# A change to a kernel

A Trainium2 kernel in raw Bass. Each change is traced through the code before it is run; then its result is given, and at the end why.

## The inputs

From the reference program:

~~~python
kernel_name = 'mk_early_fusion_d1_tok_img768_r4_259458'
~~~

The reference program's inputs, by name, type and shape:

~~~text
x: float32 [8, 3, 224, 224]
txt: float32 [8, 128, 192]
L0_tok_w: float32 [192, 768]
L0_tok_b: float32 [192]
L0_tok_cls_token: float32 [1, 1, 192]
L0_tok_pos_embedding: float32 [1, 730, 192]
L0_attn_W1: float32 [192, 384]
L0_attn_b1: float32 [384]
L0_attn_W2: float32 [192, 384]
L0_attn_b2: float32 [384]
L0_attn_conv_w: float32 [384, 1, 4]
L0_attn_conv_b: float32 [384]
L0_attn_Wf: float32 [384, 192]
L0_attn_bf: float32 [192]
L0_attn_A: float32 [384, 16]
L0_attn_WB: float32 [384, 16]
L0_attn_bB: float32 [16]
L0_attn_WC: float32 [384, 16]
L0_attn_bC: float32 [16]
L0_attn_WD: float32 [384, 384]
L0_attn_bD: float32 [384]
L0_attn_Dvec: float32 [384]
L0_ffn_phi: float32 [192, 64, 1]
L0_ffn_scale: float32 [1]
L0_ffn_w1: float32 [64, 192, 768]
L0_ffn_b1: float32 [64, 768]
L0_ffn_w2: float32 [64, 768, 192]
L0_ffn_b2: float32 [64, 192]
~~~

## The kernel

This version passes the check below. Parts that the changes do not touch are left out, as marked.

~~~python
from contextlib import ExitStack
import concourse.bass as bass
from concourse import mybir
F32 = mybir.dt.float32
F32R = mybir.dt.float32r
ALU = mybir.AluOpType
ACT = mybir.ActivationFunctionType
AX = mybir.AxisListType
B = 8
P = 128
D = 192
HALF = D // 2
HID = 384
CT = HID // P
TAPS = 4
GRID = 27
NPATCH = GRID * GRID
NIMG = NPATCH + 1
NTXT = 128
SEQ = NIMG + NTXT
BLOCKS = (GRID + 1) * GRID
CH = 3
TILES = 7
TOK = TILES * P
LASTP = NPATCH - 5 * P
CLS = 5 * P + LASTP
TXT0 = 6 * P
SPLIT = 430
LSPLIT = TOK // 2
EXP = 64
FF = 768
KJ = FF // P
GROUP = 8
NG = EXP // GROUP
PAIRS = GROUP // 2
# ... lines 36 to 41 stand in the diff
SEG = ((0, NIMG), (TXT0, TOK))
def now(x):
    return x() if callable(x) else x
def build(nc, xp, txt, wt, tb, cls, pos, w1, w2, chan, wf, bf, phi, scale, ew1, eb1, ew2, eb2, out):
    with ExitStack() as ctx:
# ... lines 47 to 50 left out
        H = sb("H", [P, B, TILES, D])
        CTt = sb("CTt", [P, B, TOK])
        XT = sb("XT", [P, 2, B, EXP])
        RC = sb("RC", [P, B, TILES])
        ident = sb("ident", [P, P])
# ... lines 56 to 63 stand in the diff
            def take(name, shape, dt=F32):
                size = 4
                for n in shape[1:]:
                    size *= n
                t = nc.alloc_sbuf_tensor_at(name, shape, dt, offset=at[0])
                at[0] += (size + 31) // 32 * 32
# ... lines 70 to 72 left out
        one = arena()
        X = one("X", [P, CH, BLOCKS])
        Wt = one("Wt", [P, CH, 2, D])
        PB = one("PB", [P, 6, D])
        W12 = one("W12", [HALF, 2, 2 * HID])
        CHAN = one("CHAN", [P, CT, TAPS + 3])
        Wf = one("Wf", [P, CT, D])
        BF = one("BF", [P, D])
        PHI = one("PHI", [HALF, 2, EXP])
        PHN = one("PHN", [HALF, 2, 2 * EXP])
# ... lines 83 to 85 left out
        XN = one("XN", [P, TILES, D])
        XN2 = one("XN2", [P, TILES, D])
        XNT = one("XNT", [HALF, 2, SEQ])
        CB, TBb = XN[:, 0, :], XN[:, 1, :]
        ones = XNT[:, 0, 0:HALF]
# ... lines 91 to 97 stand in the diff
        CS = one("CS", [P, TILES, EXP])
        CE = one("CE", [P, TILES, 2 * EXP])
        XS = one("XS", [EXP, 4 * EXP])
        st1 = one("st1", [P, TILES, 6])
# ... lines 102 to 105 left out
        st2 = one("st2", [P, TILES, 6])
# ... lines 107 to 117 left out
        es = one("es", [P, 2])
        esum = one("esum", [P, 1])
        erec = one("erec", [P, 1])
# ... lines 121 to 127 stand in the diff
        HB = two("HB", [P, KJ * EXP])
        HG = two("HG", [P, KJ * EXP])
        HH = two("HH", [P, KJ, GROUP, 2, B], F32R)
# ... lines 131 to 145 stand in the diff
        in_x = sem("in_x")
        pos_ready, cls_ready, zeroed, id_ready, a_pad = (sem(n) for n in ("pos_ready", "cls_ready", "zeroed", "id_ready", "a_pad"))
        phi_sq, phi_sum, phi_root, phi_clip, phi_rec, phi_sc, phi_ready = (sem("phi" + n) for n in "abcdefg")
        emb_done, emb_used = sem("emb_done"), sem("emb_used")
        stats1, mean1, var1, root1, rstd1, norm1 = (sem(n) for n in ("stats1", "mean1", "var1", "root1", "rstd1", "norm1"))
        stats2, mean2, var2, root2, len2, norm2 = (sem(n) for n in ("stats2", "mean2", "var2", "root2", "len2", "norm2"))
        xnt_ready, x2t_ready = sem("xnt_ready"), sem("x2t_ready")
        w_done, w_used, a_ready, g_ready = sem("w_done"), sem("w_used"), sem("a_ready"), sem("g_ready")
        tap_done, conv_done, silu_done, ag_ready = sem("tap_done"), sem("conv_done"), sem("silu_done"), sem("ag_ready")
        bf_added, wf_done, wf_used = sem("bf_added"), sem("wf_done"), sem("wf_used")
        xb_done = [sem("xb_done0"), sem("xb_done1")]
        xb_used = [sem("xb_used0"), sem("xb_used1")]
        le_ready, max_ready, exp_done, pad_done, rec_done, d_ready = (sem(n) for n in ("le_ready", "max_ready", "exp_done", "pad_done", "rec_done", "d_ready"))
# ... lines 159 to 170 stand in the diff
        def hold(eng, held):
            eng.sem_inc(held, 1)
        def load_w1(sp, s, e0):
            dst = stage(s).rearrange("p (k h) -> p k h", k=3)
            sp.dma_start(dst[:, 0:2, :], ew1[bass.ds(e0, 2), 0:P, :].rearrange("e d h -> d e h")).then_inc(staged[s], 16)
            sp.dma_start(dst[0:64, 2, :], ew1[bass.ds(e0, 1), P:D, :].rearrange("e d h -> (e d) h")).then_inc(staged[s], 16)
            sp.dma_start(dst[64:P, 2, :], ew1[bass.ds(e0 + 1, 1), P:D, :].rearrange("e d h -> (e d) h")).then_inc(staged[s], 16)
        def load_w2(sp, s, e0):
            dst = stage(s).rearrange("p (c e n) -> p c e n", c=3, e=2)
            src = ew2[bass.ds(e0, 2), :, :].rearrange("e (p c j) d -> p c e (j d)", c=3, j=2)
            for c in range(3):
                sp.dma_start(dst[:, c, :, :], src[:, c, :, :]).then_inc(staged[s], 16)
        with nc.Block() as block:
            @block.sync
            def _(sp):
                n_const = [0]
                def const(dst, src):
                    sp.dma_start(dst, src).then_inc(in_const, 16)
# ... lines 189 to 195 stand in the diff
                sp.dma_start(PB[:, 0:5, :], pos[1:1 + 5 * P, :].rearrange("(t p) d -> p t d", p=P)).then_inc(in_pos, 16)
                sp.dma_start(PB[0:LASTP, 5, :], pos[1 + 5 * P:NIMG, :]).then_inc(in_pos, 16)
                sp.dma_start(PB[LASTP:LASTP + 1, 5, :], pos[0:1, :]).then_inc(in_pos, 16)
                sp.dma_start(TBb[:, :], tb.unsqueeze(0).broadcast_to([P, D])).then_inc(in_pos, 16)
                sp.dma_start(CB[0:LASTP, :], tb.unsqueeze(0).broadcast_to([LASTP, D])).then_inc(in_pos, 16)
                sp.dma_start(CB[LASTP:LASTP + 1, :], cls).then_inc(in_pos, 16)
# ... lines 202 to 205 left out
                const(Wf[:, :, :], wf.rearrange("(c p) d -> p c d", p=P))
                const(BF[:, :], bf.unsqueeze(0).broadcast_to([P, D]))
                const(PHI[:, :, :], phi.rearrange("(s q) n o -> q s (n o)", s=2))
                const(SC[:, :], scale.unsqueeze(0).broadcast_to([HALF, 1]))
                const(b1T[:, :, :], eb1)
                const(b2e[:, :], eb2)
# ... lines 212 to 218 stand in the diff
            N_CONST = 11 * 16
            @block.gpsimd
            def _(pool):
                nc.gpsimd.memset(H[:, :, 5, :], 0.0).then_inc(zeroed, 1)
                nc.gpsimd.memset(ident[:, :], 0.0).then_inc(id_ready, 1)
                nc.gpsimd.memset(A[:, :, 0:TAPS - 1], 0.0).then_inc(a_pad, 1)
                nc.gpsimd.memset(AG[:, :, CLS + 1:TXT0], 0.0).then_inc(a_pad, 1)
                pool.wait_ge(id_ready, 1)
                nc.gpsimd.affine_select(out=ident[:, :], in_=ident[:, :], compare_op=ALU.not_equal, fill=1.0,
                                        base=0, pattern=[[-1, P]], channel_multiplier=1).then_inc(id_ready, 1)
                nc.gpsimd.memset(ones[:, :], 1.0).then_inc(id_ready, 1)
                pool.wait_ge(in_const, N_CONST)
                def add_bf(b):
                    pool.wait_ge(norm1, b * TILES + TILES)
                    h = H[:, bass.ds(b, 1), :, :].rearrange("p o t d -> p (o t) d")
                    nc.gpsimd.tensor_tensor(h, h, BF[:, :].unsqueeze(1).broadcast_to([P, TILES, D]), ALU.add).then_inc(bf_added, 1)
                def gate(b):
                    wait(pool, pad_done, b * 1)
                    for c in range(CT):
# ... lines 238 to 276 stand in the diff
                                at = s * 256 + (t % 2) * P
                                mm = nc.tensor.transpose(bank(X_BANK + j)[0:HALF, at:at + P], src[:, t, s * HALF:(s + 1) * HALF], ident[:, :])
                        mm.then_inc(xb_done[j], 1)
                def mixer_in(b, first, last):
                    pe.wait_ge(xnt_ready, b * 5 + 5)
                    for i in range(first, last):
                        c, half = i // 2, i % 2
                        lo, hi = (0, SPLIT) if half == 0 else (SPLIT, SEQ)
                        wait(pe, w_used, b * 12 + (i - 1))
                        for s in range(2):
                            mm = nc.tensor.matmul(bank(W_BANK + i % 2)[:, 0:hi - lo], W12[:, s, c * P:(c + 1) * P], XNT[:, s, lo:hi],
                                                  start=(s == 0), stop=(s == 1))
                        mm.then_inc(w_done, 1)
# ... lines 290 to 337 stand in the diff
                for s in range(2):
# ... lines 339 to 376 stand in the diff
                        elif q == 2:
                            nc.scalar.activation(XNT[:, :, 513:NIMG], src[:, :, 0:P + LASTP], ACT.Identity).then_inc(xnt_ready, 1)
                            nc.scalar.activation(XNT[:, :, 0:1], src[:, :, P + LASTP:P + LASTP + 1], ACT.Identity).then_inc(xnt_ready, 1)
                        else:
# ... lines 381 to 390 stand in the diff
                        nc.scalar.activation(A[:, c, TAPS - 1 + lo:TAPS - 1 + hi], bank(W_BANK + i % 2)[:, 0:hi - lo], ACT.Identity,
# ... lines 392 to 399 stand in the diff
                    for c in range(CT):
                        bias = CHAN[:, c, TAPS + 2:TAPS + 3]
                        act.wait_ge(w_done, b * 12 + (6 + 2 * c + 1))
                        src = bank(W_BANK)
                        nc.scalar.activation(AG[:, c, CLS:CLS + 1], src[:, 0:1], ACT.Silu, bias=bias)
                        nc.scalar.activation(AG[:, c, 0:SPLIT - 1], src[:, 1:SPLIT], ACT.Silu, bias=bias).then_inc(w_used, 1)
                        act.wait_ge(w_done, b * 12 + (6 + 2 * c + 2))
                        src = bank(W_BANK + 1)
                        nc.scalar.activation(AG[:, c, SPLIT - 1:NPATCH], src[:, 0:NIMG - SPLIT], ACT.Silu, bias=bias)
# ... lines 409 to 449 stand in the diff
                act.wait_ge(in_const, N_CONST)
                act.wait_ge(phi_sum, 1)
                nc.scalar.activation(pn[:, :], bank(W_BANK)[0:HALF, 0:EXP], ACT.Sqrt).then_inc(phi_root, 1)
# ... lines 453 to 489 stand in the diff
                        nc.vector.bn_aggr(mv1[:, t, :], st1[:, t, :]).then_inc(mean1, 1)
                    dve.wait_ge(mean1, b * TILES + TILES)
                    nc.vector.tensor_scalar(ve1[:, :], mv1[:, :, 1], EPS_LN, None, ALU.add).then_inc(var1, 1)
                    dve.wait_ge(root1, b + 1)
                    nc.vector.reciprocal(rs1[:, :], sd1[:, :]).then_inc(rstd1, 1)
                    dve.wait_ge(rstd1, b + 1)
                    for t in range(TILES):
                        nc.vector.tensor_scalar(XN[:, t, :], row(b, t), mv1[:, t, 0:1], rs1[:, t:t + 1], ALU.subtract, ALU.mult).then_inc(norm1, 1)
# ... lines 498 to 522 stand in the diff
                        nc.vector.bn_aggr(mv2[:, t, :], st2[:, t, :]).then_inc(mean2, 1)
                    dve.wait_ge(mean2, b * TILES + TILES)
                    nc.vector.tensor_scalar(ve2[:, 0, :], mv2[:, :, 1], EPS_LN, None, ALU.add).then_inc(var2, 1)
                    nc.vector.tensor_scalar(ve2[:, 1, :], mv2[:, :, 1], float(D), None, ALU.mult).then_inc(var2, 1)
                    dve.wait_ge(root2, b + 1)
                    nc.vector.reciprocal(rs2[:, :], sd2[:, 0, :]).then_inc(len2, 1)
                    dve.wait_ge(len2, b * 5 + 1)
                    nc.vector.tensor_tensor(nr2[:, :], sd2[:, 1, :], rs2[:, :], ALU.mult).then_inc(len2, 1)
                    dve.wait_ge(len2, b * 5 + 2)
                    nc.vector.tensor_scalar(nq2[:, :], nr2[:, :], EPS_L2, None, ALU.max).then_inc(len2, 1)
                    dve.wait_ge(len2, b * 5 + 3)
# ... lines 534 to 579 stand in the diff
                dve.wait_ge(in_const, N_CONST)
                nc.vector.tensor_tensor(PSQ[:, :, :], PHI[:, :, :], PHI[:, :, :], ALU.mult).then_inc(phi_sq, 1)
# ... lines 582 to 588 left out
                for s in range(2):
                    nc.vector.tensor_tensor(PHN[:, s, :].rearrange("p (r n) -> p r n", r=2), PHI[:, s, :].unsqueeze(1).broadcast_to([HALF, 2, EXP]),
                                            pr[:, :].unsqueeze(1).broadcast_to([HALF, 2, EXP]), ALU.mult).then_inc(phi_ready, 1)
                dve.wait_ge(pos_ready, 2)
                dve.wait_ge(in_cls, 16)
                norm_in(0)
# ... lines 595 to 616 stand in the diff
        ys_ready, sel_ready = sem("ys_ready"), sem("sel_ready")
        ys_sent = [sem(f"ys_sent{p}") for p in range(PAIRS)]
        yb_ready, o_done, o_ready, stored = sem("yb_ready"), sem("o_done"), sem("o_ready"), sem("stored")
        def unit_w1(g, p):
            return p if isinstance(g, int) and g == 0 else g * 8 + (2 * p - 4)
# ... lines 622 to 631 left out
        with nc.Block() as block:
            @block.sync
            def _(sp):
                def load(g, p, second):
                    k = unit_w2(g, p) if second else unit_w1(g, p)
                    wait(sp, w_spent, k * 3 - 21)
                    if second:
# ... lines 639 to 644 stand in the diff
                with sp.Fori(2, NG) as g:
                    for p in range(PAIRS):
                        load(g, p, False)
                        load(g, p, True)
                for p in range(PAIRS):
# ... lines 650 to 887 left out
~~~

## The check

Each version is built for the chip and then run in the instruction-level simulator with its race detector on. The run must end, and the outputs must be finite and agree with the reference within bounds. A version can fail by a data race, a semaphore race, a deadlock, NaN or inf, wrong values, a read of memory that it has not written, or a refusal by the build. The simulator fills memory that was never written with NaN and refuses most reads of bytes that still belong to an earlier tile.

## Change 1, to the kernel above

~~~diff
--- before.py
+++ after.py
@@ -36,6 +36,7 @@
 UNIT = 3 * FF
 CHUNK = UNIT // 3
 SLOTS = 8
+EARLY = 3
 HIS = 6
 EPS_LN = 1e-5
 EPS_L2 = 1e-12
@@ -56,8 +57,8 @@
         b1T = sb("b1T", [P, EXP, KJ])
         b2e = sb("b2e", [EXP, D])
         stage_lo_at = (now(nc.sbuf_base) + 31) // 32 * 32
-        stage_lo = nc.alloc_sbuf_tensor_at("stage_lo", [P, 4, UNIT], F32, offset=stage_lo_at)
-        base = stage_lo_at + 4 * UNIT * 4
+        stage_lo = nc.alloc_sbuf_tensor_at("stage_lo", [P, EARLY, UNIT], F32, offset=stage_lo_at)
+        base = stage_lo_at + EARLY * UNIT * 4
         end = now(nc.sbuf_usable_end)
         def arena():
             at = [base]
@@ -91,7 +92,7 @@
         X2T = one("X2T", [HALF, 2, TOK])
         PSQ = X2T[:, :, 0:EXP]
         A = one("A", [P, CT, TAPS - 1 + SEQ])
-        CV = one("CV", [P, 2, SEQ])
+        CV = one("CV", [P, CT, SEQ])
         AG = one("AG", [P, CT, TOK])
         LE = one("LE", [P, TOK])
         DT = one("DT", [P, TILES, EXP])
@@ -121,7 +122,7 @@
         rmx = one("rmx", [P, TILES])
         rsm = one("rsm", [P, TILES])
         two = arena()
-        stage_hi = two("stage_hi", [P, 4, UNIT])
+        stage_hi = two("stage_hi", [P, SLOTS - EARLY, UNIT])
         WH = two("WH", [P, HIS, CHUNK], F32R)
         XPD = two("XPD", [P, 12 * P + 416], F32R)
         HS = two("HS", [P, FF])
@@ -131,15 +132,19 @@
         SEL = two("SEL", [P, 96])
         YS = two("YS", [P, PAIRS, 2 * D])
         YB = two("YB", [P, B, D])
-        low_lo = nc.alloc_sbuf_tensor_at("low_lo", [P, 4, UNIT], F32R, offset=stage_lo_at)
-        low_hi = nc.alloc_sbuf_tensor_at("low_hi", [P, 4, UNIT], F32R, offset=base)
+        low_lo = nc.alloc_sbuf_tensor_at("low_lo", [P, EARLY, UNIT], F32R, offset=stage_lo_at)
+        low_hi = nc.alloc_sbuf_tensor_at("low_hi", [P, SLOTS - EARLY, UNIT], F32R, offset=base)
         def stage(s):
-            return stage_lo[:, s, :] if s < 4 else stage_hi[:, s - 4, :]
+            return stage_lo[:, s, :] if s < EARLY else stage_hi[:, s - EARLY, :]
         def low(s):
-            return low_lo[:, s, :] if s < 4 else low_hi[:, s - 4, :]
+            return low_lo[:, s, :] if s < EARLY else low_hi[:, s - EARLY, :]
         PS = ctx.enter_context(nc.psum_tensor("PS", [P, 8, 512], F32))
         def bank(i):
             return PS[:, i, :]
+        def slot(first, t):
+            return PS[:, first + t // 2 % 2, (t % 2) * 256:(t % 2) * 256 + D]
+        def both(first, q):
+            return PS[:, first + q % 2, :].rearrange("p (t n) -> p t n", t=2)[:, :, 0:D]
         W_BANK, E_BANK, F_BANK, X_BANK = 0, 2, 4, 6
         H_BANK, T_BANK, Y_BANK, O_BANK = 0, 2, 4, 6
         in_const, in_pos, in_cls = sem("in_const"), sem("in_pos"), sem("in_cls")
@@ -159,12 +164,17 @@
         rmax_done, dt_ready, cs_ready, ce_ready, rsum_done, xs_ready = (sem(n) for n in ("rmax_done", "dt_ready", "cs_ready", "ce_ready", "rsum_done", "xs_ready"))
         staged = [sem(f"staged{s}") for s in range(SLOTS)]
         held_pe, held_dve, held_pool = sem("held_pe"), sem("held_dve"), sem("held_pool")
-        def uses_c(b):
-            return 0 if isinstance(b, int) and b == 0 else b * 8 - 6
-        def uses_e1(b):
-            return b * 8 + (2 if isinstance(b, int) and b == B - 1 else 4)
-        def uses_e2(b):
-            return b * 8 + (5 if isinstance(b, int) and b == B - 1 else 7)
+        PER_STEP = (9, 7)
+        def uses(s, j):
+            if isinstance(s, int) and s == B:
+                return 4 + PER_STEP[j] * (B - 1) - 2
+            return s * PER_STEP[j] + (4 - PER_STEP[j])
+        def uses_norm1(b, j):
+            if isinstance(b, int) and b < 2:
+                return 2 * b
+            return uses(b - 1, j) + (6 - j)
+        def uses_inputs(s):
+            return uses(s, 0) + (8 if not isinstance(s, int) or s < B - 1 else 6)
         def wait(eng, s, n):
             if not isinstance(n, int) or n > 0:
                 eng.wait_ge(s, n)
@@ -189,7 +199,7 @@
                     n_const[0] += 1
                 def load_x(b):
                     if not (isinstance(b, int) and b == 0):
-                        sp.wait_ge(emb_done, b * 6)
+                        sp.wait_ge(emb_done, b * 3)
                     sp.dma_start(X[:, :, :], xp[bass.ds(b, 1), :, :, :].rearrange("o p c n -> (o p) c n")).then_inc(in_x, 16)
                 load_x(0)
                 const(Wt[:, :, :, :], wt)
@@ -212,7 +222,7 @@
                 sp.wait_ge(pos_ready, 2)
                 sp.wait_ge(zeroed, 1)
                 sp.dma_start(H[LASTP:LASTP + 1, :, 5, :], PB[LASTP:LASTP + 1, 5, :].unsqueeze(1).broadcast_to([1, B, D])).then_inc(in_cls, 16)
-                for p in range(PAIRS):
+                for p in range(EARLY):
                     load_w1(sp, p, 2 * p)
                 with sp.Fori(1, B) as b:
                     load_x(b)
@@ -238,39 +248,42 @@
                         pool.wait_ge(silu_done, b * CT + c + 1)
                         pool.wait_ge(g_ready, b * CT + c + 1)
                         for dst, src in ((slice(0, NPATCH), slice(1, NIMG)), (slice(CLS, CLS + 1), slice(0, 1)), (slice(TXT0, TOK), slice(NIMG, SEQ))):
-                            nc.gpsimd.tensor_tensor(AG[:, c, dst], AG[:, c, dst], CV[:, c % 2, src], ALU.mult).then_inc(ag_ready, 1)
-                def zero_pad(b, after):
-                    if after:
-                        pool.wait_ge(bf_added, b + 2)
-                    else:
-                        pool.wait_ge(ag_ready, b * 9 + 9)
-                    pool.wait_ge(le_ready, b * 2 + 2)
+                            nc.gpsimd.tensor_tensor(AG[:, c, dst], AG[:, c, dst], CV[:, c, src], ALU.mult).then_inc(ag_ready, 1)
+                def zero_pad(s):
+                    pool.wait_ge(ag_ready, s * 9)
+                    wait(pool, bf_added, B if isinstance(s, int) and s >= B - 1 else s + 1)
+                    pool.wait_ge(le_ready, s * 2)
                     hold(pool, held_pool)
                     nc.gpsimd.memset(LE[EXP:P, CLS + 1:TXT0], 0.0).then_inc(pad_done, 1)
                 add_bf(0)
-                with pool.Fori(0, B - 1) as b:
+                gate(0)
+                add_bf(1)
+                with pool.Fori(1, B - 1) as b:
+                    zero_pad(b)
                     gate(b)
                     add_bf(b + 1)
-                    zero_pad(b, True)
+                zero_pad(B - 1)
                 gate(B - 1)
-                zero_pad(B - 1, False)
+                zero_pad(B)
             @block.tensor
             def _(pe):
                 def embed(b):
                     pe.wait_ge(in_x, b * 16 + 16)
                     for t in range(6):
                         m = P if t < 5 else LASTP
-                        wait(pe, emb_used, b * 6 + (t - 1))
+                        if t % 2 == 0:
+                            wait(pe, emb_used, b * 3 + t // 4)
                         for c in range(CH):
                             for r in range(2):
                                 at = r * GRID + t * P
-                                mm = nc.tensor.matmul(bank(E_BANK + t % 2)[0:m, 0:D], X[:, c, at:at + m], Wt[:, c, r, :],
+                                mm = nc.tensor.matmul(slot(E_BANK, t)[0:m], X[:, c, at:at + m], Wt[:, c, r, :],
                                                       start=(c + r == 0), stop=(c == CH - 1 and r == 1))
-                        mm.then_inc(emb_done, 1)
+                        if t % 2:
+                            mm.then_inc(emb_done, 1)
                 def transposes(src, normed, count, n0):
                     for q in range(4):
                         j = q % 2
-                        wait(pe, xb_used[j], n0 + q // 2)
+                        wait(pe, xb_used[j], n0[j] + q // 2)
                         for t in range(2 * q, min(2 * q + 2, TILES)):
                             pe.wait_ge(normed, count + t + 1)
                             for s in range(2):
@@ -290,48 +303,56 @@
                 def mixer_out(b):
                     pe.wait_ge(ag_ready, b * 9 + 9)
                     for t in range(TILES):
-                        wait(pe, wf_used, b * TILES + (t if t == 0 else t - 1))
+                        if t % 2 == 0:
+                            wait(pe, wf_used, b * 4 + (t // 2 - 1))
                         for c in range(CT):
-                            mm = nc.tensor.matmul(bank(F_BANK + t % 2)[:, 0:D], AG[:, c, t * P:(t + 1) * P], Wf[:, c, :],
+                            mm = nc.tensor.matmul(slot(F_BANK, t), AG[:, c, t * P:(t + 1) * P], Wf[:, c, :],
                                                   start=(c == 0), stop=(c == CT - 1))
-                        mm.then_inc(wf_done, 1)
-                def logits(b):
-                    n0 = uses_e1(b)
-                    transposes(XN2, norm2, b * TILES, n0)
-                    pe.wait_ge(x2t_ready, b * 4 + 4)
+                        if t % 2 or t == TILES - 1:
+                            mm.then_inc(wf_done, 1)
+                def norm2_rows(s):
+                    transposes(XN2, norm2, s * TILES - TILES, (uses(s, 0), uses(s, 1)))
+                def logits(s):
+                    pe.wait_ge(x2t_ready, s * 4)
                     for j in range(2):
-                        pe.wait_ge(xb_used[j], n0 + 2)
-                        for s in range(2):
-                            mm = nc.tensor.matmul(bank(X_BANK + j)[:, 0:LSPLIT], PHN[:, s, :], X2T[:, s, j * LSPLIT:(j + 1) * LSPLIT],
-                                                  start=(s == 0), stop=(s == 1))
+                        pe.wait_ge(xb_used[j], uses(s, j) + 2)
+                        for h in range(2):
+                            mm = nc.tensor.matmul(bank(X_BANK + j)[:, 0:LSPLIT], PHN[:, h, :], X2T[:, h, j * LSPLIT:(j + 1) * LSPLIT],
+                                                  start=(h == 0), stop=(h == 1))
                         mm.then_inc(xb_done[j], 1)
-                def softmax_rows(b):
-                    n0 = uses_e2(b)
-                    pe.wait_ge(d_ready, b + 1)
-                    for j in range(2):
-                        pe.wait_ge(xb_used[j], n0)
-                        for t in range(4 * j, min(4 * j + 4, TILES)):
-                            mm = nc.tensor.transpose(bank(X_BANK + j)[:, (t % 4) * P:(t % 4 + 1) * P], LE[:, t * P:(t + 1) * P], ident[:, :])
+                def logit_rows(s):
+                    pe.wait_ge(le_ready, s * 2)
+                    pe.wait_ge(xb_used[0], uses(s, 0) + 3)
+                    hold(pe, held_pe)
+                    for t in range(TILES):
+                        mm = nc.tensor.transpose(bank(X_BANK)[:, t * EXP:(t + 1) * EXP], LE[0:EXP, t * P:(t + 1) * P], ident[0:EXP, 0:EXP])
+                    mm.then_inc(xb_done[0], 1)
+                def softmax_turns(s):
+                    pe.wait_ge(d_ready, s * 1)
+                    pe.wait_ge(xb_used[1], uses(s, 1) + 3)
+                    hold(pe, held_pe)
+                    for t in range(TILES):
+                        mm = nc.tensor.transpose(bank(X_BANK + 1)[:, t * EXP:(t + 1) * EXP], LE[EXP:P, t * P:(t + 1) * P], ident[EXP:P, EXP:P])
+                    mm.then_inc(xb_done[1], 1)
+                    pe.wait_ge(ce_ready, s * 1)
+                    for j, tiles in ((0, range(0, 4)), (1, range(4, TILES))):
+                        pe.wait_ge(xb_used[j], uses(s, j) + 4)
+                        for t in tiles:
+                            mm = nc.tensor.transpose(bank(X_BANK + j)[:, (t % 4) * P:(t % 4 + 1) * P], CE[:, t, :], ident[:, :])
                         mm.then_inc(xb_done[j], 1)
-                def dispatch(b):
-                    n0 = uses_e2(b)
-                    pe.wait_ge(dt_ready, b * 2 + 2)
-                    pe.wait_ge(xb_used[0], n0 + 1)
+                def inputs(s):
+                    pe.wait_ge(dt_ready, s * 1)
+                    pe.wait_ge(xb_used[0], uses(s, 0) + 5)
                     for t in range(TILES):
                         mm = nc.tensor.matmul(bank(X_BANK)[0:EXP, 0:D], DT[:, t, :], XN2[:, t, :], start=(t == 0), stop=(t == TILES - 1))
                     mm.then_inc(xb_done[0], 1)
-                    pe.wait_ge(ce_ready, b + 1)
-                    for j, tiles, n in ((1, range(0, 4), n0 + 1), (0, range(4, TILES), n0 + 2)):
-                        pe.wait_ge(xb_used[j], n)
-                        for t in tiles:
-                            mm = nc.tensor.transpose(bank(X_BANK + j)[:, (t % 4) * P:(t % 4 + 1) * P], CE[:, t, :], ident[:, :])
-                        mm.then_inc(xb_done[j], 1)
-                    pe.wait_ge(xs_ready, b * 2 + 2)
-                    pe.wait_ge(xb_used[1], n0 + 2)
+                def inputs_turn(s):
+                    pe.wait_ge(xs_ready, s * 2)
+                    pe.wait_ge(xb_used[0], uses_inputs(s))
                     hold(pe, held_pe)
-                    for s in range(2):
-                        mm = nc.tensor.transpose(bank(X_BANK + 1)[:, s * EXP:(s + 1) * EXP], XS[:, s * P:(s + 1) * P], ident[0:EXP, 0:EXP])
-                    mm.then_inc(xb_done[1], 1)
+                    for h in range(2):
+                        mm = nc.tensor.transpose(bank(X_BANK)[:, h * EXP:(h + 1) * EXP], XS[:, h * P:(h + 1) * P], ident[0:EXP, 0:EXP])
+                    mm.then_inc(xb_done[0], 1)
                 pe.wait_ge(in_const, N_CONST)
                 pe.wait_ge(id_ready, 3)
                 pe.wait_ge(phi_sq, 1)
@@ -339,38 +360,50 @@
                     mm = nc.tensor.matmul(bank(W_BANK)[0:HALF, 0:EXP], ones[:, :], PSQ[:, s, :], start=(s == 0), stop=(s == 1))
                 mm.then_inc(phi_sum, 1)
                 embed(0)
-                transposes(XN, norm1, 0, 0)
+                transposes(XN, norm1, 0, (0, 0))
                 pe.wait_ge(phi_root, 1)
                 pe.wait_ge(phi_ready, 2)
                 def step(b, before, after):
-                    mixer_in(b, 0, 6)
-                    if before:
-                        softmax_rows(b - 1)
+                    mixer_in(b, 0, 2)
+                    if before:
+                        norm2_rows(b)
+                    mixer_in(b, 2, 4)
+                    if before:
+                        logits(b)
+                    mixer_in(b, 4, 6)
+                    if before:
+                        logit_rows(b)
                     mixer_in(b, 6, 12)
                     if before:
-                        dispatch(b - 1)
+                        softmax_turns(b)
                     if after:
                         embed(b + 1)
                     mixer_out(b)
+                    if before:
+                        inputs(b)
                     if after:
-                        transposes(XN, norm1, b * TILES + TILES, uses_c(b + 1))
-                    logits(b)
+                        transposes(XN, norm1, b * TILES + TILES, (uses_norm1(b + 1, 0), uses_norm1(b + 1, 1)))
+                    if before:
+                        inputs_turn(b)
                 step(0, False, True)
                 with pe.Fori(1, B - 1) as b:
                     step(b, True, True)
                 step(B - 1, True, False)
-                softmax_rows(B - 1)
-                dispatch(B - 1)
+                norm2_rows(B)
+                logits(B)
+                logit_rows(B)
+                softmax_turns(B)
+                inputs(B)
+                inputs_turn(B)
             @block.scalar
             def _(act):
                 def root1_(b):
                     act.wait_ge(var1, b + 1)
                     nc.scalar.activation(sd1[:, :], ve1[:, :], ACT.Sqrt).then_inc(root1, 1)
                 def keep_xnt(b):
-                    n0 = uses_c(b)
                     for q in range(4):
                         j = q % 2
-                        act.wait_ge(xb_done[j], n0 + (q // 2 + 1))
+                        act.wait_ge(xb_done[j], uses_norm1(b, j) + (q // 2 + 1))
                         src = bank(X_BANK + j)[0:HALF, :].rearrange("p (s n) -> p s n", s=2)
                         if q < 2:
                             nc.scalar.activation(XNT[:, :, 1 + q * 256:1 + (q + 1) * 256], src, ACT.Identity).then_inc(xnt_ready, 1)
@@ -381,10 +414,11 @@
                             nc.scalar.activation(XNT[:, :, NIMG:SEQ], src[:, :, 0:P], ACT.Identity).then_inc(xnt_ready, 1)
                         act.wait_ge(xnt_ready, b * 5 + (q + 1 if q < 2 else q + 2))
                         act.sem_inc(xb_used[j], 1)
-                def keep_a(b):
-                    act.wait_ge(a_pad, 2)
-                    wait(act, conv_done, b * CT)
-                    for i in range(6):
+                def keep_a(b, first, last):
+                    if first == 0:
+                        act.wait_ge(a_pad, 2)
+                        wait(act, conv_done, b * CT)
+                    for i in range(first, last):
                         c, half = i // 2, i % 2
                         lo, hi = (0, SPLIT) if half == 0 else (SPLIT, SEQ)
                         act.wait_ge(w_done, b * 12 + (i + 1))
@@ -392,8 +426,8 @@
                                              bias=CHAN[:, c, TAPS + 1:TAPS + 2]).then_inc(a_ready, 1)
                         act.wait_ge(a_ready, b * 6 + (i + 1))
                         act.sem_inc(w_used, 1)
-                def combine_exp(b):
-                    act.wait_ge(cs_ready, b * 2 + 2)
+                def combine_exp(s):
+                    act.wait_ge(cs_ready, s * 1)
                     nc.scalar.activation(CE[:, :, :].rearrange("p t (r n) -> p t r n", r=2),
                                          CS[:, :, :].unsqueeze(2).broadcast_to([P, TILES, 2, EXP]), ACT.Exp).then_inc(ce_ready, 1)
                 def keep_g(b):
@@ -409,41 +443,41 @@
                         nc.scalar.activation(AG[:, c, TXT0:TOK], src[:, NIMG - SPLIT:SEQ - SPLIT], ACT.Silu, bias=bias).then_inc(w_used, 1)
                         act.wait_ge(w_used, b * 12 + (6 + 2 * c + 2))
                         act.sem_inc(g_ready, 1)
+                def silu_conv(b):
                     for c in range(CT):
                         act.wait_ge(conv_done, b * CT + (c + 1))
-                        nc.scalar.activation(CV[:, c % 2, :], CV[:, c % 2, :], ACT.Silu, bias=CHAN[:, c, TAPS:TAPS + 1]).then_inc(silu_done, 1)
-                def keep_dispatch(b):
-                    n0 = uses_e2(b)
-                    act.wait_ge(xb_done[0], n0 + 2)
+                        nc.scalar.activation(CV[:, c, :], CV[:, c, :], ACT.Silu, bias=CHAN[:, c, TAPS:TAPS + 1]).then_inc(silu_done, 1)
+                def keep_combine(s):
+                    for j, lo, hi in ((0, 0, 4 * P), (1, 4 * P, TOK)):
+                        act.wait_ge(xb_done[j], uses(s, j) + 5)
+                        nc.scalar.activation(CTt[:, bass.ds(s - 1, 1), lo:hi].rearrange("p o n -> p (o n)"), bank(X_BANK + j)[:, 0:hi - lo],
+                                             ACT.Identity).then_inc(xb_used[j], 1)
+                def keep_inputs(s):
+                    act.wait_ge(xb_done[0], uses(s, 0) + 6)
                     nc.scalar.activation(XS[:, 0:D], bank(X_BANK)[0:EXP, 0:D], ACT.Identity).then_inc(xs_ready, 1)
                     nc.scalar.activation(XS[:, D:4 * EXP], bank(X_BANK)[0:EXP, P:D], ACT.Identity).then_inc(xs_ready, 1)
-                    act.wait_ge(xs_ready, b * 2 + 2)
+                    act.wait_ge(xs_ready, s * 2)
                     act.sem_inc(xb_used[0], 1)
-                    for j, lo, hi, n in ((1, 0, 4 * P, n0 + 2), (0, 4 * P, TOK, n0 + 3)):
-                        act.wait_ge(xb_done[j], n)
-                        nc.scalar.activation(CTt[:, bass.ds(b, 1), lo:hi].rearrange("p o n -> p (o n)"), bank(X_BANK + j)[:, 0:hi - lo],
-                                             ACT.Identity).then_inc(xb_used[j], 1)
                 def root2_(b):
                     act.wait_ge(var2, b * 2 + 2)
                     nc.scalar.activation(sd2[:, :, :], ve2[:, :, :], ACT.Sqrt).then_inc(root2, 1)
-                def keep_x2t(b):
-                    n0 = uses_e1(b)
+                def keep_x2t(s):
                     for q in range(4):
                         j = q % 2
                         cols = 256 if q < 3 else P
-                        act.wait_ge(xb_done[j], n0 + (q // 2 + 1))
+                        act.wait_ge(xb_done[j], uses(s, j) + (q // 2 + 1))
                         src = bank(X_BANK + j)[0:HALF, :].rearrange("p (s n) -> p s n", s=2)[:, :, 0:cols]
                         nc.scalar.activation(X2T[:, :, q * 256:q * 256 + cols], src, ACT.Identity).then_inc(x2t_ready, 1)
-                        act.wait_ge(x2t_ready, b * 4 + (q + 1))
+                        act.wait_ge(x2t_ready, s * 4 + (q - 3))
                         act.sem_inc(xb_used[j], 1)
-                def dispatch_exp(b):
-                    n0 = uses_e1(b)
+                def keep_logits(s):
                     for j in range(2):
-                        act.wait_ge(xb_done[j], n0 + 3)
+                        act.wait_ge(xb_done[j], uses(s, j) + 3)
                         nc.scalar.activation(LE[:, j * LSPLIT:(j + 1) * LSPLIT], bank(X_BANK + j)[:, 0:LSPLIT], ACT.Identity).then_inc(le_ready, 1)
-                        act.wait_ge(le_ready, b * 2 + (j + 1))
+                        act.wait_ge(le_ready, s * 2 + (j - 1))
                         act.sem_inc(xb_used[j], 1)
-                    act.wait_ge(max_ready, b * 4 + 4)
+                def dispatch_exp(s):
+                    act.wait_ge(max_ready, s * 4)
                     for i, (lo, hi) in enumerate(SEG):
                         nc.scalar.activation(LE[EXP:P, lo:hi], LE[EXP:P, lo:hi], ACT.Exp, bias=nmx[EXP:P, :],
                                              accum_out=es[EXP:P, i:i + 1]).then_inc(exp_done, 1)
@@ -453,37 +487,59 @@
                 root1_(0)
                 keep_xnt(0)
                 def step(b, before, after):
-                    keep_a(b)
-                    if before:
-                        combine_exp(b - 1)
+                    keep_a(b, 0, 2)
+                    if before:
+                        keep_x2t(b)
+                    keep_a(b, 2, 4)
+                    if before:
+                        keep_logits(b)
+                    keep_a(b, 4, 6)
+                    if before:
+                        dispatch_exp(b)
+                        combine_exp(b)
                     keep_g(b)
-                    if before:
-                        keep_dispatch(b - 1)
+                    silu_conv(b)
+                    if before:
+                        keep_combine(b)
                     if after:
                         root1_(b + 1)
+                    root2_(b)
+                    if before:
+                        keep_inputs(b)
+                    if after:
                         keep_xnt(b + 1)
-                    root2_(b)
-                    keep_x2t(b)
-                    dispatch_exp(b)
                 step(0, False, True)
                 with act.Fori(1, B - 1) as b:
                     step(b, True, True)
                 step(B - 1, True, False)
-                combine_exp(B - 1)
-                keep_dispatch(B - 1)
+                keep_x2t(B)
+                keep_logits(B)
+                dispatch_exp(B)
+                combine_exp(B)
+                keep_combine(B)
+                keep_inputs(B)
             @block.vector
             def _(dve):
                 def row(b, t):
                     return H[:, bass.ds(b, 1), t, :].rearrange("p o d -> p (o d)")
+                def rows(b, q):
+                    return H[:, bass.ds(b, 1), 2 * q:2 * q + 2, :].rearrange("p o t d -> p (o t) d")
                 def norm_in(b):
-                    for t in range(6):
-                        m = P if t < 5 else LASTP
-                        dve.wait_ge(emb_done, b * 6 + (t + 1))
-                        nc.vector.tensor_tensor(row(b, t)[0:m], bank(E_BANK + t % 2)[0:m, 0:D], PB[0:m, t, :], ALU.add).then_inc(emb_used, 1)
-                    dve.wait_ge(emb_used, b * 6 + 6)
+                    def stats(*tiles):
+                        for t in tiles:
+                            nc.vector.bn_stats(st1[:, t, :], row(b, t)).then_inc(stats1, 1)
+                    for q in range(3):
+                        wait(dve, emb_used, b * 3 + q)
+                        dve.wait_ge(emb_done, b * 3 + (q + 1))
+                        if q < 2:
+                            nc.vector.tensor_tensor(rows(b, q), both(E_BANK, q), PB[:, 2 * q:2 * q + 2, :], ALU.add).then_inc(emb_used, 1)
+                        else:
+                            nc.vector.tensor_tensor(row(b, 4), slot(E_BANK, 4), PB[:, 4, :], ALU.add)
+                            nc.vector.tensor_tensor(row(b, 5)[0:LASTP], slot(E_BANK, 5)[0:LASTP], PB[0:LASTP, 5, :], ALU.add).then_inc(emb_used, 1)
+                        stats(*((6,), (0, 1), (2, 3))[q])
+                    dve.wait_ge(emb_used, b * 3 + 3)
                     hold(dve, held_dve)
-                    for t in range(TILES):
-                        nc.vector.bn_stats(st1[:, t, :], row(b, t)).then_inc(stats1, 1)
+                    stats(4, 5)
                     dve.wait_ge(stats1, b * TILES + TILES)
                     hold(dve, held_dve)
                     for t in range(TILES):
@@ -498,25 +554,30 @@
                 def conv(b, channels):
                     for c in channels:
                         dve.wait_ge(a_ready, b * 6 + (2 * c + 2))
-                        wait(dve, ag_ready, b * 9 + (3 if c == 2 else 0))
-                        cv = CV[:, c % 2, :]
+                        wait(dve, ag_ready, b * 9 + (3 * c - 6))
+                        cv = CV[:, c, :]
                         nc.vector.tensor_scalar(cv, A[:, c, 0:SEQ], CHAN[:, c, 0:1], None, ALU.mult).then_inc(tap_done, 1)
                         for k in range(1, TAPS):
                             dve.wait_ge(tap_done, b * 9 + (3 * c + k))
                             mm = nc.vector.scalar_tensor_tensor(out=cv, in0=A[:, c, k:k + SEQ], scalar=CHAN[:, c, k:k + 1], in1=cv, op0=ALU.mult, op1=ALU.add)
                             mm.then_inc(tap_done if k < TAPS - 1 else conv_done, 1)
-                def norm_mid(b):
+                def norm_mid(b, before):
                     dve.wait_ge(bf_added, b + 1)
-                    for t in range(TILES):
-                        if t > 0:
-                            dve.wait_ge(wf_used, b * TILES + t)
-                        dve.wait_ge(wf_done, b * TILES + (t + 1))
-                        nc.vector.tensor_tensor(row(b, t), bank(F_BANK + t % 2)[:, 0:D], row(b, t), ALU.add).then_inc(wf_used, 1)
-                        if t > 0:
-                            nc.vector.bn_stats(st2[:, t - 1, :], row(b, t - 1)).then_inc(stats2, 1)
-                    dve.wait_ge(wf_used, b * TILES + TILES)
+                    def stats(*tiles):
+                        for t in tiles:
+                            nc.vector.bn_stats(st2[:, t, :], row(b, t)).then_inc(stats2, 1)
+                    for q in range(4):
+                        wait(dve, wf_used, b * 4 + q)
+                        dve.wait_ge(wf_done, b * 4 + (q + 1))
+                        if q < 3:
+                            nc.vector.tensor_tensor(rows(b, q), both(F_BANK, q), rows(b, q), ALU.add).then_inc(wf_used, 1)
+                        else:
+                            nc.vector.tensor_tensor(row(b, 6), slot(F_BANK, 6), row(b, 6), ALU.add).then_inc(wf_used, 1)
+                        if q > 0:
+                            stats(2 * q - 2, 2 * q - 1)
+                    dve.wait_ge(wf_used, b * 4 + 4)
                     hold(dve, held_dve)
-                    nc.vector.bn_stats(st2[:, TILES - 1, :], row(b, TILES - 1)).then_inc(stats2, 1)
+                    stats(6)
                     dve.wait_ge(stats2, b * TILES + TILES)
                     hold(dve, held_dve)
                     for t in range(TILES):
@@ -534,46 +595,49 @@
                     nc.vector.reciprocal(ri2[:, :], nq2[:, :]).then_inc(len2, 1)
                     dve.wait_ge(len2, b * 5 + 4)
                     nc.vector.tensor_tensor(sc2[:, :], rs2[:, :], ri2[:, :], ALU.mult).then_inc(len2, 1)
+                    if before:
+                        dve.wait_ge(xb_done[0], uses(b, 0) + 6)
                     dve.wait_ge(len2, b * 5 + 5)
                     for t in range(TILES):
                         nc.vector.tensor_scalar(XN2[:, t, :], row(b, t), mv2[:, t, 0:1], sc2[:, t:t + 1], ALU.subtract, ALU.mult).then_inc(norm2, 1)
-                def dispatch_max(b):
-                    dve.wait_ge(le_ready, b * 2 + 2)
+                def dispatch_max(s):
+                    dve.wait_ge(le_ready, s * 2)
                     for i, (lo, hi) in enumerate(SEG):
                         nc.vector.reduce_max(mx2[EXP:P, i:i + 1], LE[EXP:P, lo:hi], AX.X).then_inc(max_ready, 1)
-                    dve.wait_ge(max_ready, b * 4 + 2)
+                    dve.wait_ge(max_ready, s * 4 - 2)
                     nc.vector.tensor_tensor(mxa[EXP:P, :], mx2[EXP:P, 0:1], mx2[EXP:P, 1:2], ALU.max).then_inc(max_ready, 1)
-                    dve.wait_ge(max_ready, b * 4 + 3)
+                    dve.wait_ge(max_ready, s * 4 - 1)
                     nc.vector.tensor_scalar(nmx[EXP:P, :], mxa[EXP:P, :], -1.0, None, ALU.mult).then_inc(max_ready, 1)
-                    dve.wait_ge(exp_done, b * 2 + 2)
+                def dispatch_scale(s):
+                    dve.wait_ge(exp_done, s * 2)
                     nc.vector.tensor_tensor(esum[EXP:P, :], es[EXP:P, 0:1], es[EXP:P, 1:2], ALU.add).then_inc(rec_done, 1)
-                    dve.wait_ge(rec_done, b * 2 + 1)
+                    dve.wait_ge(rec_done, s * 2 - 1)
                     nc.vector.reciprocal(erec[EXP:P, :], esum[EXP:P, :]).then_inc(rec_done, 1)
-                    dve.wait_ge(rec_done, b * 2 + 2)
-                    dve.wait_ge(pad_done, b + 1)
+                    dve.wait_ge(rec_done, s * 2)
+                    dve.wait_ge(pad_done, s * 1)
                     nc.vector.tensor_scalar(LE[EXP:P, :], LE[EXP:P, :], erec[EXP:P, :], None, ALU.mult).then_inc(d_ready, 1)
-                def combine_max(b):
-                    n0 = uses_e2(b)
-                    for j, (lo, hi) in enumerate(((0, 4), (4, TILES))):
-                        dve.wait_ge(xb_done[j], n0 + 1)
-                        src = bank(X_BANK + j)[:, 0:(hi - lo) * P].rearrange("p (t n) -> p t n", n=P)
-                        nc.vector.reduce_max(rmx[:, lo:hi], src[:, :, 0:EXP], AX.X).then_inc(rmax_done, 1)
-                        nc.vector.tensor_copy(DT[:, lo:hi, :], src[:, :, EXP:P]).then_inc(dt_ready, 1)
-                        dve.wait_ge(rmax_done, b * 2 + (j + 1))
-                        nc.vector.tensor_tensor(CS[:, lo:hi, :], src[:, :, 0:EXP], rmx[:, lo:hi].unsqueeze(2).broadcast_to([P, hi - lo, EXP]),
-                                                ALU.subtract).then_inc(cs_ready, 1)
-                        dve.wait_ge(cs_ready, b * 2 + (j + 1))
-                        dve.sem_inc(xb_used[j], 1)
-                def combine_sum(b):
-                    dve.wait_ge(ce_ready, b + 1)
+                def combine_max(s):
+                    dve.wait_ge(xb_done[0], uses(s, 0) + 4)
+                    src = bank(X_BANK)[:, 0:TILES * EXP].rearrange("p (t n) -> p t n", n=EXP)
+                    nc.vector.reduce_max(rmx[:, :], src, AX.X).then_inc(rmax_done, 1)
+                    dve.wait_ge(rmax_done, s * 1)
+                    nc.vector.tensor_tensor(CS[:, :, :], src, rmx[:, :].unsqueeze(2).broadcast_to([P, TILES, EXP]), ALU.subtract).then_inc(cs_ready, 1)
+                    dve.wait_ge(cs_ready, s * 1)
+                    dve.sem_inc(xb_used[0], 1)
+                def combine_sum(s):
+                    dve.wait_ge(ce_ready, s * 1)
                     nc.vector.reduce_sum(rsm[:, :], CE[:, :, 0:EXP], AX.X).then_inc(rsum_done, 1)
-                    dve.wait_ge(rsum_done, b * 2 + 1)
-                    nc.vector.reciprocal(RC[:, bass.ds(b, 1), :].rearrange("p o t -> p (o t)"), rsm[:, :]).then_inc(rsum_done, 1)
-                def keep_xt(b):
-                    n0 = uses_e2(b)
-                    dve.wait_ge(xb_done[1], n0 + 3)
-                    nc.vector.tensor_copy(XT[:, :, bass.ds(b, 1), :].rearrange("p s o n -> p s (o n)"),
-                                          bank(X_BANK + 1)[:, 0:2 * EXP].rearrange("p (s n) -> p s n", s=2)).then_inc(xb_used[1], 1)
+                    dve.wait_ge(rsum_done, s * 2 - 1)
+                    nc.vector.reciprocal(RC[:, bass.ds(s - 1, 1), :].rearrange("p o t -> p (o t)"), rsm[:, :]).then_inc(rsum_done, 1)
+                def keep_dispatch(s):
+                    dve.wait_ge(xb_done[1], uses(s, 1) + 4)
+                    nc.vector.tensor_copy(DT[:, :, :], bank(X_BANK + 1)[:, 0:TILES * EXP].rearrange("p (t n) -> p t n", n=EXP)).then_inc(dt_ready, 1)
+                    dve.wait_ge(dt_ready, s * 1)
+                    dve.sem_inc(xb_used[1], 1)
+                def keep_xt(s):
+                    dve.wait_ge(xb_done[0], uses_inputs(s) + 1)
+                    nc.vector.tensor_copy(XT[:, :, bass.ds(s - 1, 1), :].rearrange("p h o n -> p h (o n)"),
+                                          bank(X_BANK)[:, 0:2 * EXP].rearrange("p (h n) -> p h n", h=2)).then_inc(xb_used[0], 1)
                 dve.wait_ge(in_pos, 6 * 16)
                 nc.vector.tensor_tensor(PB[:, 0:5, :], PB[:, 0:5, :], TBb[:, :].unsqueeze(1).broadcast_to([P, 5, D]), ALU.add).then_inc(pos_ready, 1)
                 nc.vector.tensor_tensor(PB[0:LASTP + 1, 5, :], PB[0:LASTP + 1, 5, :], CB[0:LASTP + 1, :], ALU.add).then_inc(pos_ready, 1)
@@ -595,22 +659,28 @@
                 def step(b, before, after):
                     conv(b, (0, 1))
                     if before:
-                        combine_max(b - 1)
+                        dispatch_max(b)
+                        combine_max(b)
                     conv(b, (2,))
                     if before:
-                        combine_sum(b - 1)
-                        keep_xt(b - 1)
+                        dispatch_scale(b)
+                        combine_sum(b)
+                        keep_dispatch(b)
                     if after:
                         norm_in(b + 1)
-                    norm_mid(b)
-                    dispatch_max(b)
+                    norm_mid(b, before)
+                    if before:
+                        keep_xt(b)
                 step(0, False, True)
                 with dve.Fori(1, B - 1) as b:
                     step(b, True, True)
                 step(B - 1, True, False)
-                combine_max(B - 1)
-                combine_sum(B - 1)
-                keep_xt(B - 1)
+                dispatch_max(B)
+                combine_max(B)
+                dispatch_scale(B)
+                combine_sum(B)
+                keep_dispatch(B)
+                keep_xt(B)
         hi_done, lo_done, w_spent = sem("hi_done"), sem("lo_done"), sem("w_spent")
         xpd_zero, xp_hi, xp_ready = sem("xpd_zero"), sem("xp_hi"), sem("xp_ready")
         hs_ready, t_done, hb_ready, hg_ready, hh_hi, hh_ready = (sem(n) for n in ("hs_ready", "t_done", "hb_ready", "hg_ready", "hh_hi", "hh_ready"))
@@ -639,6 +709,8 @@
                         load_w2(sp, slot_w2(g, p), g * GROUP + (2 * p - GROUP))
                     else:
                         load_w1(sp, slot_w1(g, p), g * GROUP + 2 * p)
+                for p in range(EARLY, PAIRS):
+                    load(0, p, False)
                 for p in range(PAIRS):
                     load(1, p, False)
                     load(1, p, True)
~~~

### Trace

1. The hunks in order.
 - `EARLY = 3` splits the eight stage slots 3 + 5. `base` drops by one UNIT, and `low_lo`/`low_hi` follow.
 - `CV` gets CT channels.
 - `slot` and `both` pack two tiles per PSUM bank.
 - `uses`, `uses_norm1` and `uses_inputs` replace the old counters.
 - `load_x` waits on `emb_done` in threes. The first block stages only `EARLY` units.
 - Pool: `zero_pad(s)` moves ahead of `gate`.
 - PE: embed and mixer_out work in pairs. norm2_rows and logits move into the next step; logit_rows, softmax_turns, inputs and inputs_turn replace softmax_rows and dispatch there.
 - ACT and DVE: matching splits, a new wait in `norm_mid`, and `DT`, `CS`, `XS`, `XT` handled for s - 1.
 - Second block: `load(0, p, False)` for p = 3.

2. Space. UNIT is 2304 floats, 9216 bytes, so `base` falls by 9216. In arena one `CV` grows by 858*4 = 3432 bytes, so its end falls. In arena two `stage_hi` grows by 9216 from the lower base, so `WH` and all after it keep their addresses. `low_hi` at `base` with five units matches `stage_hi`. Nothing overflows.

3. Is slot 3 loaded over live data? It now lies in arena one's bytes, but it is loaded in the second `nc.Block()`, after the first has ended. `unit_w1(0, 3)` is 3, and the wait is 3*3-21 = -12, skipped. The expert index is 6, as before. `slot_w1` is among the left-out lines; its group-0 value is not printed.

4. X-bank uses per step. Bank 0: norm2_rows 2, logits 1, logit_rows 1, CE turn 1, inputs 1, XN transposes 2, inputs_turn 1, total 9. Bank 1: 2, 1, LE turn 1, CE turn 1, XN 2, total 7. `PER_STEP = (9, 7)` agrees. Before step 1 each bank has 2 + 2 = 4 uses, and `uses(1, j)` = 4. Step 7 starts at 58 and 46 and has no XN transposes, ending at 65 and 51. `uses(B, j)` gives 4+63-2 = 65 and 4+49-2 = 51.

5. Offsets inside a step. `uses_norm1` for b ≥ 2 adds 6 or 5, which is what precedes the XN transposes. For b = 0 and 1 it gives 0 and 2. `uses_inputs` adds 8, or 6 when no XN transposes run (s = 7 and 8). In the middle step s = 3, bank 0 starts at 22: x2t takes done 23 and 24, logits 25, logit_rows 26, CE turn 27, inputs 28, XN 29 and 30, inputs_turn 31. `keep_xt` waits for 22+8+1 = 31.

6. Does every bank use get one release? Bank 0: keep_x2t twice, keep_logits, combine_max, keep_combine, keep_inputs, keep_xnt twice, keep_xt: nine. Bank 1: two, keep_logits, keep_dispatch, keep_combine, two: seven. ACT and DVE both increment `xb_used[0]`, but each increment waits for an `xb_done` that PE gives only after the previous release, so no two compete for a count.

7. Embed pairs. t = 0 waits 3b, t = 2 waits 3b, t = 4 waits 3b+1. Banks are 2, 3, 2, so t = 4 follows the release of pair 0. The second start flag in a bank clears bits, not data, as the Trainium skill's PSUM page states, and the even tile's group is finished by then. DVE reads only after the pair's `emb_done`, so no collision arises.

8. Mixer_out pairs. Waits are 4b-1, 4b, 4b+1, 4b+2 for banks 4, 5, 4, 5. Pair 2 of the previous batch is count 4b-1 and tile 6 is 4b. `wf_done` rises at t = 1, 3, 5, 6, four per batch, matching q+1 in `norm_mid`.

9. Statistics read-after-write. In `norm_in`, stats(0, 1) follow `wait(dve, emb_used, b*3 + 1)`, stats(2, 3) follow 3b+2, and stats(4, 5) follow 3b+3. The row 4 add carries no increment. The row 5 add behind it on the same engine does. Could row 4 still be in flight? DVE is strict FIFO, and the DVE page describes a pipeline flush between ops but warns that it alone does not make the read safe. Here the reader also waits for the completion of an intervening op issued after row 4, and that page names one intervening DVE op as sufficient. stats(6) reads the text rows; their load is left out, but `in_const` and `in_cls` waits precede `norm_in(0)`. In `norm_mid` each stats pair follows `wf_used` of its own add.

10. Conv and CV. The wait is 9b+3c-6: for c = 0, 1, 2 the counts 9b-6, 9b-3, 9b are exactly the gates of batch b-1 on that channel. At b = 0 all are skipped. Pool reads `CV[:, c, src]`, the same channel that ACT and DVE write.

11. XN2 lifetime. `inputs(b)` now reads batch b-1's XN2 while `norm_mid(b)` would overwrite it. `dve.wait_ge(xb_done[0], uses(b, 0) + 6)` is the inputs matmul itself. Can that wait cycle? inputs needs mixer_out (its `wf_used` comes earlier in norm_mid), `dt_ready` (keep_dispatch, earlier on DVE) and used +5 (keep_combine, before root2_ on ACT). No cycle.

12. LE. `keep_logits(s)` needs done +3 on both banks, which PE issues after softmax_turns(s-1). logit_rows reads partitions 0..63 while exp, memset and scale touch 64..127. The pad memset covers columns 730..767, outside `SEG`, and `pad_done` ≥ s gates the scale. softmax_turns waits for `d_ready`.

13. Pool order. zero_pad(1) needs ag 9, bf 2, le 2, all reachable. The loop gives s = 1..6, then 7 with bf 8, then 8 with ag 72 and le 16. gate(b) needs `pad_done` ≥ b, already issued.

14. Cross-engine order in step b. PE i = 4 needs `w_used` 12b+3, after keep_a(2, 4). logit_rows needs keep_logits, placed before keep_a(4, 6), whose PE inputs were already issued. combine_max precedes conv(2), and silu_conv waits for conv(2). combine_exp needs only combine_max. norm_in(b+1) needs root1_, after keep_combine, whose bank-1 release by keep_dispatch comes earlier on DVE. Everything advances.

15. Legality. The transposes `LE[EXP:P]` with `ident[EXP:P, EXP:P]` both start at partition 64 and give [128, 64] fp32. Seven make 448 columns, within a bank. The two row tiles write different banks, 6 and 7. DVE ops have one PSUM input each.

16. Other buffers. DT is rewritten after `norm_mid(s-1)` saw inputs finish. CE is rewritten after cs_ready s, past the waited sum and keep_combine. XS is rewritten after a later `xb_done[0]`, behind inputs_turn. `max_ready` 4s-2, 4s-1, 4s and `x2t_ready` 4s-3..4s match their increments.

17. Weighing: no fault found. The riskiest new access is the XN2 rewrite under `inputs`, closed by `xb_done[0]` at `uses(b, 0) + 6`. The remaining doubt is the unseen slot function and second block. The forecast is a pass.

Verdict before the run: it passes the check (chance of passing: 86 in 100).

### Result

The version passed the check.

## Why change 1 passed

A near version failed with a data race:

~~~text
RaceCondition: Single-core race (core 0)
WRITE(XN2_63) without proper synchronization with prior op READ(XN2_63) which is PE instruction #268, but this WRITE is only synchronized with PE instructions through #267.
Prior Instruction I-717 :  PE Matmult wait:S[xb_used0]>=R[PE_tmp_484] out=[dt.float32@PS_set+3072:[[4096, 64], [1, 192]]] in=[dt.float32@XN2_63_set:[[1344, 128], [1, 192]], dt.float32@DT_70_set:[[448, 128], [1, 64]]] start_tensor_calc=True stop_tensor_calc=False tile_size=(128, 64) tile_position=(0, 0) 
[cut]
~~~

From that version to this one:

~~~diff
--- before.py
+++ after.py
@@ -562,5 +562,5 @@
                             mm = nc.vector.scalar_tensor_tensor(out=cv, in0=A[:, c, k:k + SEQ], scalar=CHAN[:, c, k:k + 1], in1=cv, op0=ALU.mult, op1=ALU.add)
                             mm.then_inc(tap_done if k < TAPS - 1 else conv_done, 1)
-                def norm_mid(b):
+                def norm_mid(b, before):
                     dve.wait_ge(bf_added, b + 1)
                     def stats(*tiles):
@@ -596,4 +596,6 @@
                     dve.wait_ge(len2, b * 5 + 4)
                     nc.vector.tensor_tensor(sc2[:, :], rs2[:, :], ri2[:, :], ALU.mult).then_inc(len2, 1)
+                    if before:
+                        dve.wait_ge(xb_done[0], uses(b, 0) + 6)
                     dve.wait_ge(len2, b * 5 + 5)
                     for t in range(TILES):
@@ -667,5 +669,5 @@
                     if after:
                         norm_in(b + 1)
-                    norm_mid(b)
+                    norm_mid(b, before)
                     if before:
                         keep_xt(b)
~~~

The easiest thing to break was the lifetime of `XN2`. `inputs(s)` now runs after `mixer_out(b)` and reads the previous batch's `XN2[:, t, :]`, while `norm_mid(b, before)` writes the next batch into the same tile. The two batches share one buffer.

The DVE's last `wf_done` wait covers PE only up to the end of `mixer_out`, and the `inputs` matmuls come next. Without the added wait, nothing orders them before the write. The near version's message shows this: the prior read is a PE Matmult waiting on `xb_used0`, with `XN2_63` and `DT_70` as inputs and start set, which is the first `inputs` matmul. It is PE #268, and the write is synchronized only through #267, likely the last `mixer_out` matmul.

`dve.wait_ge(xb_done[0], uses(b, 0) + 6)` closes it. The increment sits on the last `inputs` matmul, bank 0's sixth use in the step. MATMULs complete in order (TensorE page), so all seven reads are done. At b = 0, `before` is false and no earlier reader exists.

In the kernel before the change, `keep_xt(b - 1)` stood ahead of `norm_mid(b)` and waited on `xb_done[1]` for a turn issued after the dispatch matmuls. The rule comes from the code and the message: a rewrite must be ordered behind the last reader, as by a wait for a count that the last reader, or a later matmul or transpose behind it on PE, reaches.

On a chip. No chip run of this version is shown, and a pass in the simulator leaves that open.

The trace in hindsight. The forecast was right. Step 11 decided it: it named the overwrite of batch b-1's `XN2`, tied `uses(b, 0) + 6` to the `inputs` matmul and ruled out a cycle. Steps 4 and 5 supply the count: 2 + 1 + 1 + 1 + 1 = 6. Step 3 left `slot_w1` open because its lines are not printed; step 9 did the same for the text-row load. In this simulator, the pass settles the doubt left in step 17 about the unseen slot function and second block.

To carry over. When a software pipeline moves a consumer later and its buffer stays single, check that the next batch's writer is ordered behind that consumer, as by a wait for a count raised by it, especially where the old order got the wait from a block that now stands after the writer.
